# A change to a kernel

A Trainium2 kernel in raw Bass. Each change is traced through the code before it is run; then its result is given, and at the end why.

## The inputs

From the reference program:

~~~python
kernel_name = 'mk_xattn_ffn_d2_seqx_r8_2cc354'
~~~

The reference program's inputs, by name, type and shape:

~~~text
x: float32 [2, 512, 128]
ctx_1024: float32 [2, 77, 128]
L0_xattn_Wq: float32 [128, 128]
L0_xattn_bq: float32 [128]
L0_xattn_Wk: float32 [128, 128]
L0_xattn_bk: float32 [128]
L0_xattn_Wv: float32 [128, 128]
L0_xattn_bv: float32 [128]
L0_xattn_scale: float32 [1, 1, 128]
L0_ffn_Wr: float32 [8, 128]
L0_ffn_W1: float32 [8, 512, 128]
L0_ffn_W2: float32 [8, 128, 256]
L1_xattn_Wq: float32 [128, 128]
L1_xattn_Wkv: float32 [128, 256]
L1_ffn_W1: float32 [512, 128]
L1_ffn_b1: float32 [512]
L1_ffn_W2: float32 [128, 512]
L1_ffn_b2: float32 [128]
~~~

## The kernel

This version passes the check below. Parts that the changes do not touch are left out, as marked.

~~~python
import concourse.bass as bass
from concourse import mybir
from contextlib import ExitStack
import numpy as np
P = 128
B, N_TOK, C = 2, 512, 128
CTX = 77
HEADS = 16
HEAD_DIM = C // HEADS
EXPERTS, FFN = 8, 256
TILES = N_TOK // P
CHUNKS_PER_EXPERT = FFN // P
CHUNKS = EXPERTS * CHUNKS_PER_EXPERT
FF1 = 4 * C
FF1_CHUNKS = FF1 // P
KV_COLS = C + HEADS
W2_LAG = 3
CATCH_UP = 11
TAIL_WARM = [14, 6, 12, 4, 6]
WARM = [4, 0, 9, 2, 8, 2]
RAW = 4
FOCUS_EPS = 1e-6
LN_EPS = 1e-5
PACK = {}
_at = 0
for _name, _width in (("scale_bq", 2), ("ctxT", B * CTX), ("Wkv0", 2 * C), ("ident", C), ("Wq0", C),
                      ("Wkv1", 2 * C), ("Wq1T", C), ("WrT", EXPERTS), ("b1", FF1_CHUNKS), ("b2", 1),
                      ("kv_mask", KV_COLS), ("iota", EXPERTS)):
    PACK[_name] = (_at, _at + _width)
    _at += _width
PACK_COLS = _at
FIRST_COLS = PACK["Wq0"][1]
ROW_COLS = B * 2 * C
def build(nc, x, pack, rows, w1, w2, ternary_w, out):
    f32, f32r, u32 = mybir.dt.float32, mybir.dt.float32r, mybir.dt.uint32
    ALU, ACT, AX = mybir.AluOpType, mybir.ActivationFunctionType, mybir.AxisListType
    ctx = ExitStack()
    with ctx:
        def sb(name, shape, dt=f32):
            return ctx.enter_context(nc.sbuf_tensor(name, shape, dt))
        def sem(name):
            return ctx.enter_context(nc.semaphore(name))
        def bank(name):
            return ctx.enter_context(nc.psum_tensor(name, [P, 512], f32))
        def per_half(name, shape, dt=f32):
            return [sb(f"{name}_{h}", shape, dt) for h in range(B)]
        small = sb("small", [P, PACK_COLS])
        row_sb = sb("row_sb", [1, ROW_COLS])
        w1_raw = sb("w1_raw", [P, RAW, 2 * FFN])
        w2_raw = sb("w2_raw", [P, RAW, CHUNKS_PER_EXPERT, C])
        tw_raw = sb("tw_raw", [P, 2, FF1])
        x_in = per_half("x_in", [P, TILES, C])
        def packed(name):
            a, b = PACK[name]
            return small[:, a:b]
# ... lines 56 to 61 left out
        tern = sb("tern", [P, 2, FF1], f32r)
# ... lines 63 to 93 left out
        LN = range(8)
# ... lines 95 to 138 left out
        yT = q_six
        SG, SW, AB, HL = 3, 3, 3, 4
# ... lines 141 to 146 left out
        gelu = [q_relu[0], q_relu[1], q_sq[0], q_sq[1]]
        gelu_hi, gelu_lo = hid_hi, hid_lo
# ... lines 149 to 153 left out
        side1 = bank("side1")
        y_ps = [spread_ps, side0]
# ... lines 156 to 160 left out
        small_in, rest_in, rows_in, tw_in = sem("small_in"), sem("rest_in"), sem("rows_in"), sem("tw_in")
# ... lines 162 to 186 left out
        xn2_hi_ready, xn2T_ready, xn2_lo_ready = sem("xn2_hi_ready"), sem("xn2T_ready"), sem("xn2_lo_ready")
        logits_ready, logits_read, gap_ready, gap_tanh_ready = (
            sem("logits_ready"), sem("logits_read"), sem("gap_ready"), sem("gap_tanh_ready"))
        route_ready, routeT_ps_ready, routeT_ready = (
            sem("route_ready"), sem("routeT_ps_ready"), sem("routeT_ready"))
        spread_ready, route_b_ready = sem("spread_ready"), sem("route_b_ready")
        gate_ready, val_ready = sem("gate_ready"), sem("val_ready")
        silu_ready, gated_ready, hid_ready = sem("silu_ready"), sem("gated_ready"), sem("hid_ready")
        hid_hi_ready, hid_lo_ready, w2_done = sem("hid_hi_ready"), sem("hid_lo_ready"), sem("w2_done")
        acc_ready, moeT_ready, moe_ps_ready, x2_ready = (
            sem("acc_ready"), sem("moeT_ready"), sem("moe_ps_ready"), sem("x2_ready"))
        xn3T_ready, score_ps_ready, s_shift_ready, s_exp_ready = (
            sem("xn3T_ready"), sem("score_ps_ready"), sem("s_shift_ready"), sem("s_exp_ready"))
        probsT_ps_ready, probsT_ready = sem("probsT_ps_ready"), sem("probsT_ready")
        att1_ps_ready, x3_ready = sem("att1_ps_ready"), sem("x3_ready")
        xn4_hi_ready, xn4_lo_ready = sem("xn4_hi_ready"), sem("xn4_lo_ready")
        ff_ps_ready, gelu_ready, gelu_hi_ready, gelu_lo_ready = (
            sem("ff_ps_ready"), sem("gelu_ready"), sem("gelu_hi_ready"), sem("gelu_lo_ready"))
        y_ps_ready, y_ready, y_stored = sem("y_ps_ready"), sem("y_ready"), sem("y_stored")
        dve_chain, act_chain, pool_chain = sem("dve_chain"), sem("act_chain"), sem("pool_chain")
        def ln_index(layer, h, which):
            return 4 * layer + 2 * h + which
        def rests(n):
            return {2: [], 3: [0], 4: [1], 5: [2, 3]}.get(n, [n - 2] if n > 5 else [])
        block = ctx.enter_context(nc.Block())
        @block.sync
        def _(sp_q):
            sp_q.dma_start(row_sb[:, :], rows).then_inc(rows_in, 16)
            sp_q.dma_start(x_in[0][:, :, :], x[0].rearrange("(p t) c -> p t c", t=TILES)).then_inc(x_loaded[0], 16)
            sp_q.dma_start(small[:, 0:FIRST_COLS], pack[:, 0:FIRST_COLS]).then_inc(small_in, 16)
            sp_q.dma_start(x_in[1][:, :, :], x[1].rearrange("(p t) c -> p t c", t=TILES)).then_inc(x_loaded[1], 16)
            sp_q.dma_start(small[:, FIRST_COLS:], pack[:, FIRST_COLS:]).then_inc(rest_in, 16)
            for e in range(EXPERTS):
                if e >= RAW:
                    sp_q.wait_ge(w_lo_ready, 2 * (e - RAW) + 2)
                sp_q.dma_start(w1_raw[:, e % RAW, :], w1[:, e, :]).then_inc(w1_in[e], 16)
                sp_q.dma_start(w2_raw[:, e % RAW, :, :], w2[:, e, :, :]).then_inc(w2_in[e], 16)
                if e == RAW - 1:
                    sp_q.dma_start(tw_raw[:, :, :], ternary_w).then_inc(tw_in, 16)
            for h in range(B):
                sp_q.wait_ge(y_ready, h + 1)
                sp_q.dma_start(out[:, h, :], yT[h][:, :]).then_inc(y_stored, 16)
            sp_q.wait_ge(y_stored, 16 * B)
        @block.gpsimd
        def _(pool):
            nc.gpsimd.memset(ones[:, :], 1.0).then_inc(ones_set, 1)
            nc.gpsimd.memset(half_power[:, :], 0.5).then_inc(powers_set, 1)
            nc.gpsimd.memset(neg_half_power[:, :], -0.5).then_inc(powers_set, 1)
            nc.gpsimd.memset(v_ones[:, :, C:KV_COLS], 1.0).then_inc(v_ones_set, 1)
            pool.wait_ge(powers_set, 2)
            def rstd(i):
                pool.wait_ge(var_ready[i], 1)
                nc.gpsimd.tensor_tensor(ln_rstd[i][:, :], ln_var[i][:, :], neg_half_power[:, 0:TILES],
                                        ALU.pow).then_inc(rstd_ready[i], 1)
            def k_root():
                pool.wait_ge(k_ratio_ready, 1)
                nc.gpsimd.tensor_tensor(k_factor[:, :], k_ratio[:, :], half_power[0:CTX, 0:B],
                                        ALU.pow).then_inc(k_factor_ready, 1)
            def q_root(h):
                pool.wait_ge(q_ratio_ready, h + 1)
                nc.gpsimd.tensor_tensor(q_inv[h][:, :], q_ratio[h][:, :], half_power[:, 0:TILES],
                                        ALU.pow).then_inc(q_inv_ready, 1)
            def w1_rest(e):
                pool.wait_ge(w_hi_ready, 2 * e + 1)
                nc.gpsimd.tensor_tensor(w1_lo[:, e, :], w1_raw[:, e % RAW, :], w1_hi[:, e, :].bitcast(f32),
                                        ALU.subtract).then_inc(w_lo_ready, 1)
            def w2_rest(e):
                pool.wait_ge(w_hi_ready, 2 * e + 2)
                nc.gpsimd.tensor_tensor(w2_lo[:, e, :, :], w2_raw[:, e % RAW, :, :], w2_hi[:, e, :, :].bitcast(f32),
                                        ALU.subtract).then_inc(w_lo_ready, 1)
            def weigh(n):
                pool.wait_ge(gated_ready, n + 1)
                pool.wait_ge(route_b_ready, n // CHUNKS_PER_EXPERT + 1)
                if n >= AB:
                    pool.wait_ge(hid_lo_ready, n - AB + 1)
                nc.gpsimd.tensor_tensor(hid[n % AB][:, :], gated[n % SW][:, :],
                                        route_b[(n // CHUNKS_PER_EXPERT) % 2][:, :],
                                        ALU.mult).then_inc(hid_ready, 1)
            def ff_round(h, c):
                k = FF1_CHUNKS * h + c
                pool.wait_ge(gelu_ready, k + 1)
                if h:
                    pool.wait_ge(y_ps_ready, h)
                else:
                    pool.wait_ge(w2_done, B * CHUNKS - HL + c + 1)
                nc.gpsimd.tensor_scalar(gelu_hi[c][:, :], gelu[c][:, :], 1.0, 0.0, ALU.mult, ALU.add).then_inc(gelu_hi_ready, 1)
            rstd(ln_index(0, 0, 0))
            w1_rest(0)
            w2_rest(0)
            k_root()
            w1_rest(1)
            w2_rest(1)
            rstd(ln_index(0, 1, 0))
            q_root(0)
# ... lines 281 to 287 left out
            for e in range(5, 8):
                w1_rest(e)
                w2_rest(e)
            for n in range(B * CHUNKS - 1):
                weigh(n)
                if n == 2:
                    q_root(1)
                if n == 7:
                    rstd(ln_index(0, 1, 1))
                if n == 22:
                    rstd(ln_index(1, 0, 0))
            rstd(ln_index(1, 1, 0))
            rstd(ln_index(1, 0, 1))
            ff_round(0, 0)
            ff_round(0, 1)
            rstd(ln_index(1, 1, 1))
            ff_round(0, 2)
            ff_round(0, 3)
            for c in range(FF1_CHUNKS):
                ff_round(1, c)
        @block.scalar
        def _(act):
            def w_hi(e):
                act.wait_ge(w1_in[e], 16)
                nc.scalar.activation(w1_hi[:, e, :], w1_raw[:, e % RAW, :], ACT.Copy).then_inc(w_hi_ready, 1)
                act.wait_ge(w2_in[e], 16)
                nc.scalar.activation(w2_hi[:, e, :, :], w2_raw[:, e % RAW, :, :], ACT.Copy).then_inc(w_hi_ready, 1)
            def softplus():
                act.wait_ge(small_in, 16)
                a, _b = PACK["scale_bq"]
                nc.scalar.activation(sp_abs[:, :], small[:, a:a + 1], ACT.Abs).then_inc(act_chain, 1)
                act.wait_ge(act_chain, 1)
                nc.scalar.activation(sp_exp[:, :], sp_abs[:, :], ACT.Exp, scale=-1.0).then_inc(act_chain, 1)
                act.wait_ge(act_chain, 2)
                nc.scalar.activation(sp_ln[:, :], sp_exp[:, :], ACT.Ln, bias=1.0).then_inc(sp_ln_ready, 1)
            def k_squares(src, dst, ready, row, done):
                act.wait_ge(ready, 1)
                for b in range(B):
                    nc.scalar.activation(dst[:, b, :], src[:, b, :], ACT.Square,
                                         accum_out=k_sums[:, row, b:b + 1]).then_inc(done, 1)
            def ctx1_reads():
                act.wait_ge(k1T_ps_ready, 1)
                nc.scalar.activation(k1T[:, :], val_ps[0][:, 0:B * CTX], ACT.Copy).then_inc(k1T_ready, 1)
                act.wait_ge(v1_ps_ready, 1)
                nc.scalar.activation(v1[:, :, :], val_ps[1][0:CTX, 0:B * C].rearrange("p (b c) -> p b c", b=B),
                                     ACT.Copy).then_inc(v1_ready, 1)
            def wqk_read():
                act.wait_ge(wqk_ps_ready, 1)
                nc.scalar.activation(wq_k1T[:, :], val_ps[0][:, 0:B * CTX], ACT.Copy).then_inc(wqk_ready, 1)
            def abs_sums():
                act.wait_ge(tw_in, 16)
                for i in range(2):
                    if i:
                        act.wait_ge(abs_ready, i)
                    nc.scalar.activation(below[:, :], tw_raw[:, i, :], ACT.Abs,
                                         accum_out=abs_sum[:, i:i + 1]).then_inc(abs_ready, 1)
            def copy_T(dst, src, i, done):
                act.wait_ge(lnT_ps_ready[i], 1)
                nc.scalar.activation(dst[:, :], src[:, :], ACT.Copy).then_inc(done, 1)
            def q_first(h):
                act.wait_ge(q_ps_ready, h + 1)
                act.wait_ge(sp_ready, 1)
                nc.scalar.activation(q_relu[h][:, :], q_ps[h][:, :], ACT.Relu, bias=bq_inv_sp[:, :],
                                     scale=inv_sp[:, :]).then_inc(q_relu_ready, 1)
            def q_square(h):
                act.wait_ge(q_relu_ready, h + 1)
                nc.scalar.activation(q_sq[h][:, :], q_relu[h][:, :], ACT.Square, bias=eps_inv_sp[:, :]).then_inc(q_sq_ready, 1)
            def q_sixth(h):
                act.wait_ge(q_cube_ready, h + 1)
                nc.scalar.activation(q_six[h][:, :], q_cube[h][:, :], ACT.Square).then_inc(q_six_ready, 1)
            def xn2_columns(h):
                if h:
                    act.wait_ge(xn2_lo_ready, h)
                    act.wait_ge(logits_ready, h)
                copy_T(xn2T, side0, ln_index(0, h, 1), xn2T_ready)
                nc.scalar.activation(xn2_hi[h][:, :], side0[:, :], ACT.Copy).then_inc(xn2_hi_ready, 1)
            def keep_att0():
                act.wait_ge(att0_ps_ready, 2)
                act.wait_ge(q_sums_ready, 2)
                for bank_sb, bank_ps, cols in zip(att0_in[1], att0_ps[1], (P + 2 * KV_COLS, 2 * KV_COLS)):
                    nc.scalar.activation(bank_sb[:, 0:cols], bank_ps[:, 0:cols], ACT.Copy).then_inc(att0_kept, 1)
            def route_tanh(h):
                act.wait_ge(gap_ready, h + 1)
                nc.scalar.activation(gap_tanh[h][:, :], gap[h][:, :], ACT.Tanh, scale=0.5).then_inc(gap_tanh_ready, 1)
            def silu(n):
                act.wait_ge(gate_ready, n + 1)
                if n >= SG:
                    act.wait_ge(gated_ready, n - SG + 1)
                nc.scalar.activation(silu_g[n % SG][:, :], gate_ps[n % 2][:, :], ACT.Silu).then_inc(silu_ready, 1)
            def read_spread(g):
                act.wait_ge(spread_ready, g + 1)
                if g >= 2:
                    act.wait_ge(hid_ready, CHUNKS_PER_EXPERT * (g - 1))
                nc.scalar.activation(route_b[g % 2][:, :], spread_ps[:, :], ACT.Copy).then_inc(route_b_ready, 1)
            def hid_round(n):
                act.wait_ge(hid_ready, n + 1)
                if n >= HL:
                    act.wait_ge(w2_done, n - HL + 1)
                nc.scalar.activation(hid_hi[n % HL][:, :], hid[n % AB][:, :], ACT.Copy).then_inc(hid_hi_ready, 1)
            def read_acc(h):
                act.wait_ge(acc_ready, h + 1)
                nc.scalar.activation(moeT[h][:, :], acc_ps[:, :], ACT.Copy).then_inc(moeT_ready, 1)
            def softmax_exp(h):
                act.wait_ge(s_shift_ready, h + 1)
                nc.scalar.activation(s_exp[h][:, :, :], s_shift[h][:, :, :], ACT.Exp,
                                     scale=float(1.0 / np.sqrt(C))).then_inc(s_exp_ready, 1)
            def read_probsT(h):
                act.wait_ge(probsT_ps_ready, h + 1)
                nc.scalar.activation(probsT[h][:, :], side1[0:CTX, :], ACT.Copy).then_inc(probsT_ready, 1)
            def ff_gelu(h, c):
                k = FF1_CHUNKS * h + c
                act.wait_ge(ff_ps_ready, k + 1)
                if h:
                    act.wait_ge(gelu_lo_ready, k - FF1_CHUNKS + 1)
                a, _b = PACK["b1"]
                nc.scalar.activation(gelu[c][:, :], ff_ps[c][:, :], ACT.Gelu,
                                     bias=small[:, a + c:a + c + 1]).then_inc(gelu_ready, 1)
            def finish_last():
                act.wait_ge(y_ps_ready, B)
                a, b = PACK["b2"]
                nc.scalar.activation(yT[B - 1][:, :], y_ps[B - 1][:, :], ACT.Identity,
                                     bias=small[:, a:b]).then_inc(y_ready, 1)
            nc.scalar.preload_act_table_set("natural_log_exp_and_others")
            softplus()
            nc.scalar.preload_act_table_set("silu_and_others")
            w_hi(0)
            copy_T(xn1T[0], side0, ln_index(0, 0, 0), xn1T_ready)
            k_squares(k_div, k_sq, k_div_ready, 0, k_sq_ready)
            q_first(0)
            k_squares(k_cube, k_six, k_cube_ready, 1, k_six_ready)
            q_square(0)
            w_hi(1)
# ... lines 420 to 434 left out
            route_tanh(0)
            for n in range(B * CHUNKS):
                if n == CHUNKS + W2_LAG:
                    read_acc(0)
                silu(n)
# ... lines 440 to 475 left out
        def _(dve):
            links = [0]
            def link(ins):
                links[0] += 1
                ins.then_inc(dve_chain, 1)
                dve.wait_ge(dve_chain, links[0])
            def ln_sums(src, i):
                for t in range(TILES):
                    last = nc.vector.bn_stats(ln_stats[i][:, t, :], src[:, t, :])
                link(last)
            def ln_var_sum(i):
                for t in range(TILES):
                    last = nc.vector.bn_aggr(ln_mv[i][:, t, :], ln_stats[i][:, t, :])
                link(last)
                nc.vector.tensor_scalar(ln_var[i][:, :], ln_mv[i][:, :, 1], LN_EPS, None, ALU.add).then_inc(var_ready[i], 1)
            def ln_begin(src, i):
                ln_sums(src, i)
                ln_var_sum(i)
            def ln_end(src, i):
                dve.wait_ge(rstd_ready[i], 1)
                for t in range(TILES):
                    nc.vector.tensor_scalar(ln_out[i][:, t, :], src[:, t, :], ln_mv[i][:, t, 0:1],
                                            ln_rstd[i][:, t:t + 1], ALU.subtract, ALU.mult).then_inc(ln_ready[i], 1)
            def softplus_end():
                dve.wait_ge(small_in, 16)
                dve.wait_ge(sp_ln_ready, 1)
                a, b = PACK["scale_bq"]
                link(nc.vector.scalar_tensor_tensor(out=sp[:, :], in0=small[:, a:a + 1], scalar=0.0, in1=sp_ln[:, :],
                                                    op0=ALU.max, op1=ALU.add))
                link(nc.vector.reciprocal(inv_sp[:, :], sp[:, :]))
                nc.vector.tensor_scalar(inv_diag[:, :], ident, inv_sp[:, :], None, ALU.mult).then_inc(inv_diag_ready, 1)
                nc.vector.tensor_scalar(eps_inv_sp[:, :], inv_sp[:, :], FOCUS_EPS, None, ALU.mult)
                nc.vector.tensor_tensor(bq_inv_sp[:, :], inv_sp[:, :], small[:, a + 1:b], ALU.mult).then_inc(sp_ready, 1)
            def keys_first():
                dve.wait_ge(kv_ps_ready, 1)
# ... lines 511 to 517 left out
            def keys_cube():
                dve.wait_ge(k_sq_ready, B)
                nc.vector.tensor_tensor(k_cube[:, :, :], k_sq[:, :, :], k_div[:, :, :], ALU.mult).then_inc(k_cube_ready, 1)
            def keys_ratio():
                dve.wait_ge(k_six_ready, B)
                link(nc.vector.reciprocal(k_rec[:, :], k_sums[:, 1, :]))
                nc.vector.tensor_tensor(k_ratio[:, :], k_sums[:, 0, :], k_rec[:, :], ALU.mult).then_inc(k_ratio_ready, 1)
            def keys_end():
                dve.wait_ge(k_factor_ready, 1)
                for b in range(B):
                    last = nc.vector.tensor_scalar(k_feat[:, b, :], k_cube[:, b, :], k_factor[:, b:b + 1], None, ALU.mult)
                last.then_inc(k_feat_ready, 1)
            def kv_mask():
                dve.wait_ge(kvh_ps_ready, 1)
                dve.wait_ge(rest_in, 16)
                nc.vector.tensor_tensor(kv_heads[:, :, :],
                                        acc_ps[:, 0:B * KV_COLS].rearrange("p (b c) -> p b c", b=B),
                                        packed("kv_mask").unsqueeze(1).broadcast_to([P, B, KV_COLS]),
                                        ALU.mult).then_inc(kvh_ready, 1)
            def select_round():
                nc.vector.tensor_tensor(select[:, :, :],
                                        ident[0:2 * EXPERTS, 0:EXPERTS].unsqueeze(2).broadcast_to([2 * EXPERTS, EXPERTS, P]),
                                        ident[0:2 * EXPERTS, EXPERTS:2 * EXPERTS].unsqueeze(2).broadcast_to([2 * EXPERTS, EXPERTS, P]),
                                        ALU.add).then_inc(select_ready, 1)
            def q_third(h):
                dve.wait_ge(q_sq_ready, h + 1)
                nc.vector.scalar_tensor_tensor(out=q_cube[h][:, :], in0=q_relu[h][:, :], scalar=eps_inv_sp[:, :],
                                               in1=q_sq[h][:, :], op0=ALU.add, op1=ALU.mult).then_inc(q_cube_ready, 1)
            def att0_begin(h):
                dve.wait_ge(q_sums_ready, h + 1)
                if h:
                    dve.wait_ge(att0_kept, 2)
                link(nc.vector.reciprocal(q_rec[h][:, :], att0_in[h][0][:, 0:TILES]))
                nc.vector.tensor_tensor(q_ratio[h][:, :], att0_in[h][0][:, TILES:2 * TILES], q_rec[h][:, :],
                                        ALU.mult).then_inc(q_ratio_ready, 1)
# ... lines 553 to 574 left out
            def xn2_rest(h):
                dve.wait_ge(xn2T_ready, h + 1)
                dve.wait_ge(xn2_hi_ready, h + 1)
                nc.vector.tensor_tensor(xn2_lo[h][:, :], xn2T[:, :], xn2_hi[h][:, :].bitcast(f32),
                                        ALU.subtract).then_inc(xn2_lo_ready, 1)
# ... lines 580 to 609 left out
            def route_T(h):
                dve.wait_ge(routeT_ps_ready, h + 1)
                nc.vector.tensor_copy(routeT[h][:, :], side1[0:2 * EXPERTS, :]).then_inc(routeT_ready, 1)
            def hidden(n):
                dve.wait_ge(val_ready, n + 1)
                dve.wait_ge(silu_ready, n + 1)
                if n >= SW:
                    dve.wait_ge(hid_ready, n - SW + 1)
                nc.vector.tensor_tensor(gated[n % SW][:, :], val_ps[n % 2][:, :], silu_g[n % SG][:, :],
                                        ALU.mult).then_inc(gated_ready, 1)
            def weigh_last(n):
                dve.wait_ge(gated_ready, n + 1)
                dve.wait_ge(route_b_ready, n // CHUNKS_PER_EXPERT + 1)
                dve.wait_ge(hid_ready, n)
                dve.wait_ge(hid_lo_ready, n - AB + 1)
                nc.vector.tensor_tensor(hid[n % AB][:, :], gated[n % SW][:, :],
                                        route_b[(n // CHUNKS_PER_EXPERT) % 2][:, :],
                                        ALU.mult).then_inc(hid_ready, 1)
            def hidden_rest(n):
                dve.wait_ge(hid_hi_ready, n + 1)
                if n >= HL:
                    dve.wait_ge(w2_done, n - HL + 1)
                nc.vector.tensor_tensor(hid_lo[n % HL][:, :], hid[n % AB][:, :], hid_hi[n % HL][:, :].bitcast(f32),
                                        ALU.subtract).then_inc(hid_lo_ready, 1)
            def thresholds():
                dve.wait_ge(abs_ps_ready, 1)
                link(nc.vector.tensor_scalar(t_scale[:, :], side0[:, 0:2], 1.0 / (FF1 * C), 1e-8, ALU.mult, ALU.max))
                nc.vector.tensor_scalar(t_hi[:, :], t_scale[:, :], 0.5, None, ALU.mult)
                link(nc.vector.tensor_scalar(t_lo[:, :], t_scale[:, :], -0.5, None, ALU.mult))
            def ternary(i):
                if i:
                    dve.wait_ge(tern_ready, i)
                link(nc.vector.tensor_scalar(below[:, :], tw_raw[:, i, :], t_lo[:, i:i + 1], None, ALU.is_lt))
                nc.vector.scalar_tensor_tensor(out=tern[:, i, :], in0=tw_raw[:, i, :], scalar=t_hi[:, i:i + 1],
                                               in1=below[:, :], op0=ALU.is_gt, op1=ALU.subtract).then_inc(tern_ready, 1)
            def add_moe(h):
                dve.wait_ge(moe_ps_ready, h + 1)
                nc.vector.tensor_tensor(x2[h][:, :, :], layer1_ps[h][:, :].rearrange("p (t c) -> p t c", t=TILES),
                                        x1[h][:, :, :], ALU.add).then_inc(x2_ready, 1)
                dve.wait_ge(x2_ready, h + 1)
            def softmax_shift(h):
                dve.wait_ge(score_ps_ready, h + 1)
                sc = layer1_ps[h][:, 0:TILES * CTX].rearrange("p (t k) -> p t k", t=TILES)
                link(nc.vector.tensor_reduce(s_max[h][:, :], sc, AX.X, ALU.max))
                nc.vector.tensor_tensor(s_shift[h][:, :, :], sc, s_max[h][:, :].unsqueeze(2).broadcast_to([P, TILES, CTX]),
                                        ALU.subtract).then_inc(s_shift_ready, 1)
            def softmax_sum(h):
                dve.wait_ge(s_exp_ready, h + 1)
                link(nc.vector.tensor_reduce(s_sum[h][:, :], s_exp[h][:, :, :], AX.X, ALU.add))
                link(nc.vector.reciprocal(s_inv[h][:, :], s_sum[h][:, :]))
            def add_att1(h):
                dve.wait_ge(att1_ps_ready, h + 1)
                for t in range(TILES):
                    nc.vector.scalar_tensor_tensor(out=x3[h][:, t, :], in0=layer1_ps[h][:, t * P:(t + 1) * P],
                                                   scalar=s_inv[h][:, t:t + 1], in1=x2[h][:, t, :],
                                                   op0=ALU.mult, op1=ALU.add).then_inc(x3_ready, 1)
                dve.wait_ge(x3_ready, TILES * (h + 1))
            def xn4_rest(h):
                dve.wait_ge(xn4_hi_ready, h + 1)
                nc.vector.tensor_tensor(xn4_lo[h][:, :], layer1_ps[h][:, :], xn4_hi[h][:, :].bitcast(f32),
                                        ALU.subtract).then_inc(xn4_lo_ready, 1)
            def ff_rest(h, c):
                k = FF1_CHUNKS * h + c
                dve.wait_ge(gelu_hi_ready, k + 1)
                nc.vector.tensor_tensor(gelu_lo[c][:, :], gelu[c][:, :], gelu_hi[c][:, :].bitcast(f32),
                                        ALU.subtract).then_inc(gelu_lo_ready, 1)
            def finish_first():
                dve.wait_ge(y_ps_ready, 1)
                a, b = PACK["b2"]
                nc.vector.tensor_scalar(yT[0][:, :], y_ps[0][:, :], small[:, a:b], None, ALU.add).then_inc(y_ready, 1)
            dve.wait_ge(x_loaded[0], 16)
            ln_begin(x_in[0], ln_index(0, 0, 0))
            softplus_end()
            ln_end(x_in[0], ln_index(0, 0, 0))
            keys_first()
            keys_cube()
            dve.wait_ge(x_loaded[1], 16)
            ln_begin(x_in[1], ln_index(0, 1, 0))
            keys_ratio()
# ... lines 689 to 701 left out
            route_weights(0)
            for n in range(B * CHUNKS):
                hidden(n)
                if n == 0:
# ... lines 706 to 738 left out
                if n == 23:
                    ln_var_sum(ln_index(1, 0, 0))
                if n == 24:
                    ln_end(x2[0], ln_index(1, 0, 0))
                if n == 29:
                    softmax_shift(0)
            weigh_last(B * CHUNKS - 1)
            hidden_rest(B * CHUNKS - 2)
            hidden_rest(B * CHUNKS - 1)
            add_moe(1)
            ln_begin(x2[1], ln_index(1, 1, 0))
            softmax_sum(0)
            add_att1(0)
            ln_end(x2[1], ln_index(1, 1, 0))
            ln_begin(x3[0], ln_index(1, 0, 1))
            softmax_shift(1)
            ln_end(x3[0], ln_index(1, 0, 1))
            softmax_sum(1)
            xn4_rest(0)
            add_att1(1)
            ln_begin(x3[1], ln_index(1, 1, 1))
            ff_rest(0, 0)
            ff_rest(0, 1)
            ln_end(x3[1], ln_index(1, 1, 1))
            ff_rest(0, 2)
            xn4_rest(1)
            ff_rest(0, 3)
            finish_first()
            for c in range(FF1_CHUNKS):
                ff_rest(1, c)
        @block.tensor
        def _(pe):
            def ln_T(dst, i):
                for t in range(TILES):
                    pe.wait_ge(ln_ready[i], t + 1)
                    last = nc.tensor.transpose(dst[:, t * P:(t + 1) * P], ln_out[i][:, t, :], ident)
                last.then_inc(lnT_ps_ready[i], 1)
            def keep_warm(ps, passes):
                for _ in range(passes):
                    nc.tensor.matmul(ps[:, 0:P], ones[:, :], ones[:, :], start=True, stop=True)
            def bias_rows():
                pe.wait_ge(rows_in, 16)
                nc.tensor.matmul(gate_ps[0][0:CTX, :], ones[0:1, 0:CTX], row_sb[:, :], start=True, stop=False)
            def inverse_row():
                pe.wait_ge(inv_diag_ready, 1)
                nc.tensor.matmul(gate_ps[1][0:CTX, 0:C], ones[:, 0:CTX], inv_diag[:, :],
                                 start=True, stop=True).then_inc(inv_row_ps_ready, 1)
            def ctx0_keys_values():
                a, b = PACK["Wkv0"]
                pe.wait_ge(small_in, 16)
                for i in range(B):
                    last = nc.tensor.matmul(gate_ps[0][0:CTX, i * 2 * C:(i + 1) * 2 * C], ctxT[:, i * CTX:(i + 1) * CTX],
                                            small[:, a:b], start=False, stop=(i == B - 1))
                last.then_inc(kv_ps_ready, 1)
            def ctx1_keys_values():
                a, _b = PACK["Wkv1"]
                pe.wait_ge(rest_in, 16)
                nc.tensor.matmul(val_ps[0][:, 0:B * CTX], small[:, a:a + C], ctxT, start=True, stop=True).then_inc(k1T_ps_ready, 1)
                for i in range(B):
                    last = nc.tensor.matmul(val_ps[1][0:CTX, i * C:(i + 1) * C], ctxT[:, i * CTX:(i + 1) * CTX],
                                            small[:, a + C:a + 2 * C], start=True, stop=True)
                last.then_inc(v1_ps_ready, 1)
            def ctx1_wq_keys():
                pe.wait_ge(k1T_ready, 1)
                nc.tensor.matmul(val_ps[0][:, 0:B * CTX], packed("Wq1T"), k1T[:, :], start=True, stop=True).then_inc(wqk_ps_ready, 1)
            def head_sums():
                pe.wait_ge(k_feat_ready, 1)
# ... lines 806 to 810 left out
                last.then_inc(kvh_ps_ready, 1)
            def q_project(h):
                pe.wait_ge(xn1T_ready, h + 1)
                if h:
                    pe.wait_ge(k_div_ready, 1)
                nc.tensor.matmul(q_ps[h][:, :], packed("Wq0"), xn1T[h][:, :], start=True, stop=True).then_inc(q_ps_ready, 1)
            def sum_squares(h):
                pe.wait_ge(q_sq_ready, h + 1)
                if h:
                    pe.wait_ge(kvh_ready, 1)
                else:
                    pe.wait_ge(xn1T_ready, 1)
                for t in range(TILES):
                    nc.tensor.matmul(att0_ps[h][0][:, t:t + 1], q_sq[h][:, t * P:(t + 1) * P], ones[:, 0:1],
                                     start=True, stop=True)
            def sum_sixths(h):
                pe.wait_ge(q_six_ready, h + 1)
                for t in range(TILES):
                    last = nc.tensor.matmul(att0_ps[h][0][:, TILES + t:TILES + t + 1], q_six[h][:, t * P:(t + 1) * P],
                                            ones[:, 0:1], start=True, stop=True)
                last.then_inc(q_sums_ready, 1)
# ... lines 832 to 864 left out
            def spread(g):
                h, e = divmod(g, EXPERTS)
                pe.wait_ge(routeT_ready, h + 1)
                pe.wait_ge(select_ready, 1)
                if g:
                    pe.wait_ge(route_b_ready, g)
                else:
                    pe.wait_ge(att0_kept, 2)
                nc.tensor.matmul(spread_ps[:, :], select[:, e, :], routeT[h][:, :], start=True, stop=True).then_inc(spread_ready, 1)
            def up(n, h, e):
                c = n % CHUNKS_PER_EXPERT
                gate, val = gate_ps[n % 2][:, :], val_ps[n % 2][:, :]
                for ps, col, done in ((gate, FFN + c * P, gate_ready), (val, c * P, val_ready)):
# ... lines 878 to 882 left out
                    pe.wait_ge(xn2_lo_ready, h + 1)
                    nc.tensor.matmul(ps, hi, xn2_lo[h][:, :], start=False, stop=True).then_inc(done, 1)
            def chunk_up(n):
                h, j = divmod(n, CHUNKS)
# ... lines 887 to 899 left out
            def downs(n):
                if n == CATCH_UP:
                    return [n - W2_LAG - 1, n - W2_LAG]
                lag = W2_LAG + 1 if n < CATCH_UP else W2_LAG
                return [n - lag] if n >= lag else []
            def chunk_down(m):
                h, j = divmod(m, CHUNKS)
                e, c = divmod(j, CHUNKS_PER_EXPERT)
                if m == 0:
                    pe.wait_ge(att0_kept, 2)
                if j == 0 and h:
                    pe.wait_ge(moeT_ready, h)
                pe.wait_ge(hid_lo_ready, m + 1)
                hi, lo = hid_hi[m % HL][:, :], hid_lo[m % HL][:, :]
                nc.tensor.matmul(acc_ps[:, :], w2_lo[:, e, c, :], hi, start=(j == 0), stop=False)
                nc.tensor.matmul(acc_ps[:, :], w2_hi[:, e, c, :], lo, start=False, stop=False)
                nc.tensor.matmul(acc_ps[:, :], w2_hi[:, e, c, :], hi, start=False, stop=(j == CHUNKS - 1)).then_inc(w2_done, 1)
                if j == CHUNKS - 1:
                    pe.wait_ge(w2_done, m + 1)
                    pe.sem_inc(acc_ready, 1)
            def ternary_sum():
                pe.wait_ge(abs_ready, 2)
                pe.wait_ge(xn2T_ready, B)
                nc.tensor.matmul(side0[:, 0:2], ones[:, :], abs_sum[:, :], start=True, stop=True).then_inc(abs_ps_ready, 1)
            def moe_turn(h):
                pe.wait_ge(moeT_ready, h + 1)
                if h == 0:
                    pe.wait_ge(tern_ready, 1)
                for t in range(TILES):
                    last = nc.tensor.transpose(layer1_ps[h][:, t * P:(t + 1) * P], moeT[h][:, t * P:(t + 1) * P], ident)
                last.then_inc(moe_ps_ready, 1)
            def scores(h):
                pe.wait_ge(xn3T_ready, h + 1)
                pe.wait_ge(x2_ready, h + 1)
                pe.wait_ge(wqk_ready, 1)
                for t in range(TILES):
                    last = nc.tensor.matmul(layer1_ps[h][:, t * CTX:(t + 1) * CTX], xn3T[h][:, t * P:(t + 1) * P],
                                            wq_k1T[:, h * CTX:(h + 1) * CTX], start=True, stop=True)
                last.then_inc(score_ps_ready, 1)
            def probs_turn(h):
                pe.wait_ge(s_exp_ready, h + 1)
                for t in range(TILES):
                    last = nc.tensor.transpose(side1[0:CTX, t * P:(t + 1) * P], s_exp[h][:, t, :], ident)
                last.then_inc(probsT_ps_ready, 1)
            def att1_products(h):
                pe.wait_ge(probsT_ready, h + 1)
                for t in range(TILES):
                    last = nc.tensor.matmul(layer1_ps[h][:, t * C:(t + 1) * C], probsT[h][:, t * P:(t + 1) * P], v1[:, h, :],
                                            start=True, stop=True)
                last.then_inc(att1_ps_ready, 1)
            def residual_T(h):
                pe.wait_ge(x3_ready, TILES * (h + 1))
                if h == 0:
                    pe.wait_ge(route_b_ready, B * EXPERTS)
                else:
                    pe.wait_ge(xn4_lo_ready, h)
                for t in range(TILES):
                    nc.tensor.matmul(y_ps[h][:, t * P:(t + 1) * P], x3[h][:, t, :], ident, start=(t == 0), stop=False,
                                     skip_group_check=True)
            def ff_up_hi(h):
                pe.wait_ge(xn4_hi_ready, h + 1)
                pe.wait_ge(tern_ready, 2)
                for c in range(FF1_CHUNKS):
                    if h:
                        pe.wait_ge(gelu_ready, c + 1)
                    elif c == 0:
                        pe.wait_ge(silu_ready, B * CHUNKS)
                    elif c == 2:
                        pe.wait_ge(gated_ready, B * CHUNKS)
                    nc.tensor.matmul(ff_ps[c][:, :], tern[:, 0, c * P:(c + 1) * P], xn4_hi[h][:, :],
                                     start=True, stop=False)
            def ff_up_lo(h):
                pe.wait_ge(xn4_lo_ready, h + 1)
                for c in range(FF1_CHUNKS):
                    nc.tensor.matmul(ff_ps[c][:, :], tern[:, 0, c * P:(c + 1) * P], xn4_lo[h][:, :],
                                     start=False, stop=True).then_inc(ff_ps_ready, 1)
            def ff_down(h, c):
                pe.wait_ge(gelu_lo_ready, FF1_CHUNKS * h + c + 1)
                w = tern[:, 1, c * P:(c + 1) * P]
                nc.tensor.matmul(y_ps[h][:, :], w, gelu_lo[c][:, :], start=False, stop=False, skip_group_check=True)
                last = nc.tensor.matmul(y_ps[h][:, :], w, gelu_hi[c][:, :], start=False, stop=(c == FF1_CHUNKS - 1),
                                        skip_group_check=True)
                if c == FF1_CHUNKS - 1:
                    last.then_inc(y_ps_ready, 1)
            pe.wait_ge(ones_set, 1)
            keep_warm(acc_ps, WARM[0])
            bias_rows()
            keep_warm(acc_ps, WARM[1])
            ctx0_keys_values()
            inverse_row()
            ln_T(side0, ln_index(0, 0, 0))
            ctx1_keys_values()
            q_project(0)
            keep_warm(spread_ps, WARM[2])
            sum_squares(0)
            sum_sixths(0)
            head_sums()
            att0_products(0)
            ln_T(spread_ps, ln_index(0, 1, 0))
            pe.wait_ge(v1_ready, 1)
            keep_warm(val_ps[1], WARM[3])
            q_project(1)
            ctx1_wq_keys()
            keep_warm(val_ps[1], WARM[4])
            sum_squares(1)
            att0_products(1)
            pe.wait_ge(att0_read, 1)
            ln_T(side0, ln_index(0, 0, 1))
            sum_sixths(1)
            keep_warm(val_ps[1], WARM[5])
            router(0)
            for n in range(B * CHUNKS):
                chunk_up(n)
                if n == 1:
# ... lines 1014 to 1035 left out
                if n == 26:
                    pe.wait_ge(routeT_ready, 2)
                    ln_T(side1, ln_index(1, 0, 0))
                if n == 28:
                    scores(0)
            chunk_down(B * CHUNKS - 3)
            chunk_down(B * CHUNKS - 2)
            probs_turn(0)
            chunk_down(B * CHUNKS - 1)
            moe_turn(1)
            att1_products(0)
            pe.wait_ge(silu_ready, B * CHUNKS)
            keep_warm(gate_ps[0], TAIL_WARM[0])
            pe.wait_ge(probsT_ready, 1)
            ln_T(side1, ln_index(1, 1, 0))
            residual_T(0)
            scores(1)
            keep_warm(gate_ps[0], TAIL_WARM[1])
            probs_turn(1)
            ln_T(side0, ln_index(1, 0, 1))
            att1_products(1)
            ff_up_hi(0)
            ff_up_lo(0)
            residual_T(1)
            pe.wait_ge(probsT_ready, 2)
            keep_warm(side1, TAIL_WARM[2])
            ff_down(0, 0)
            ff_down(0, 1)
            ln_T(acc_ps, ln_index(1, 1, 1))
            keep_warm(side1, TAIL_WARM[3])
            ff_up_hi(1)
            ff_down(0, 2)
            ff_up_lo(1)
            ff_down(0, 3)
            keep_warm(side1, TAIL_WARM[4])
            for c in range(FF1_CHUNKS):
                ff_down(1, c)
def kernel(x, ctx_1024, L0_xattn_Wq, L0_xattn_bq, L0_xattn_Wk, L0_xattn_bk, L0_xattn_Wv, L0_xattn_bv,
           L0_xattn_scale, L0_ffn_Wr, L0_ffn_W1, L0_ffn_W2, L1_xattn_Wq, L1_xattn_Wkv, L1_ffn_W1,
           L1_ffn_b1, L1_ffn_W2, L1_ffn_b2):
    import concourse.bacc as bacc
    from concourse.bass_utils import run_bass_kernel_spmd
    f = np.float32
    a = [np.asarray(v) for v in (ctx_1024, L0_xattn_Wq, L0_xattn_bq, L0_xattn_Wk, L0_xattn_bk, L0_xattn_Wv,
                                 L0_xattn_bv, L0_xattn_scale, L0_ffn_Wr, L0_ffn_W1, L0_ffn_W2, L1_xattn_Wq,
                                 L1_xattn_Wkv, L1_ffn_W1, L1_ffn_b1, L1_ffn_W2, L1_ffn_b2)]
    ctx_, wq0, bq, wk0, bk, wv0, bv, scale, wr, w1, w2, wq1, wkv1, tw1, b1, tw2, b2 = a
    head = np.arange(C) // HEAD_DIM
    kv_mask = np.concatenate([head[:, None] == head[None, :], head[:, None] == np.arange(HEADS)[None, :]], 1).astype(f)
    iota = np.tile(np.arange(EXPERTS, dtype=f), (P, 1))
    parts = {
        "ctxT": ctx_.reshape(B * CTX, C).T, "Wkv0": np.concatenate([wk0, wv0], 1), "Wq0": wq0,
        "scale_bq": np.stack([scale.reshape(C), bq], 1), "ident": np.eye(C, dtype=f), "Wkv1": wkv1, "Wq1T": wq1.T,
        "WrT": wr.T, "b1": b1.reshape(FF1_CHUNKS, P).T, "b2": b2.reshape(C, 1), "kv_mask": kv_mask, "iota": iota,
    }
    arrays = {
        "x": np.ascontiguousarray(np.asarray(x)),
        "pack": np.ascontiguousarray(np.concatenate([parts[k] for k in PACK], 1)),
        "rows": np.concatenate([bk, bv, bk, bv]).reshape(1, ROW_COLS),
        "w1": np.ascontiguousarray(w1.transpose(2, 0, 1)),
        "w2": np.ascontiguousarray(w2.reshape(EXPERTS, C, CHUNKS_PER_EXPERT, P).transpose(3, 0, 2, 1)),
        "ternary_w": np.ascontiguousarray(np.stack([tw1.T, tw2.reshape(C, FF1_CHUNKS, P).transpose(2, 1, 0).reshape(P, FF1)], 1)),
    }
    nc = bacc.Bacc("TRN2", target_bir_lowering=False, num_devices=1)
    args = [nc.dram_tensor(n, v.shape, mybir.dt.from_np(v.dtype), kind="ExternalInput").ap() for n, v in arrays.items()]
    out = nc.dram_tensor("out", (P, B, N_TOK), mybir.dt.float32, kind="ExternalOutput").ap()
    build(nc, *args, out)
    r = run_bass_kernel_spmd(nc, [arrays], core_ids=[0])
    got = np.asarray(r.results[0]["out"])
    return np.ascontiguousarray(got.reshape(C, B, TILES, P).transpose(1, 3, 2, 0).reshape(B, N_TOK, C))
~~~

## The check

Each version is built for the chip and then run in the instruction-level simulator with its race detector on. The run must end, and the outputs must be finite and agree with the reference within bounds. A version can fail by a data race, a semaphore race, a deadlock, NaN or inf, wrong values, a read of memory that it has not written, or a refusal by the build. The simulator fills memory that was never written with NaN and refuses most reads of bytes that still belong to an earlier tile.

## Change 1, to the kernel above

~~~diff
--- before.py
+++ after.py
@@ -16,8 +16,8 @@
 KV_COLS = C + HEADS
 W2_LAG = 3
 CATCH_UP = 11
-TAIL_WARM = [14, 6, 12, 4, 6]
-WARM = [4, 0, 9, 2, 8, 2]
+TAIL_WARM = [14, 4, 12, 4]
+WARM = [5, 0, 6, 2, 8, 2]
 RAW = 4
 FOCUS_EPS = 1e-6
 LN_EPS = 1e-5
@@ -193,8 +193,8 @@
         gate_ready, val_ready = sem("gate_ready"), sem("val_ready")
         silu_ready, gated_ready, hid_ready = sem("silu_ready"), sem("gated_ready"), sem("hid_ready")
         hid_hi_ready, hid_lo_ready, w2_done = sem("hid_hi_ready"), sem("hid_lo_ready"), sem("w2_done")
-        acc_ready, moeT_ready, moe_ps_ready, x2_ready = (
-            sem("acc_ready"), sem("moeT_ready"), sem("moe_ps_ready"), sem("x2_ready"))
+        moeT_ready, moe_ps_ready, x2_ready = (
+            sem("moeT_ready"), sem("moe_ps_ready"), sem("x2_ready"))
         xn3T_ready, score_ps_ready, s_shift_ready, s_exp_ready = (
             sem("xn3T_ready"), sem("score_ps_ready"), sem("s_shift_ready"), sem("s_exp_ready"))
         probsT_ps_ready, probsT_ready = sem("probsT_ps_ready"), sem("probsT_ready")
@@ -211,7 +211,6 @@
         block = ctx.enter_context(nc.Block())
         @block.sync
         def _(sp_q):
-            sp_q.dma_start(row_sb[:, :], rows).then_inc(rows_in, 16)
             sp_q.dma_start(x_in[0][:, :, :], x[0].rearrange("(p t) c -> p t c", t=TILES)).then_inc(x_loaded[0], 16)
             sp_q.dma_start(small[:, 0:FIRST_COLS], pack[:, 0:FIRST_COLS]).then_inc(small_in, 16)
             sp_q.dma_start(x_in[1][:, :, :], x[1].rearrange("(p t) c -> p t c", t=TILES)).then_inc(x_loaded[1], 16)
@@ -262,13 +261,9 @@
                 nc.gpsimd.tensor_tensor(hid[n % AB][:, :], gated[n % SW][:, :],
                                         route_b[(n // CHUNKS_PER_EXPERT) % 2][:, :],
                                         ALU.mult).then_inc(hid_ready, 1)
-            def ff_round(h, c):
-                k = FF1_CHUNKS * h + c
-                pool.wait_ge(gelu_ready, k + 1)
-                if h:
-                    pool.wait_ge(y_ps_ready, h)
-                else:
-                    pool.wait_ge(w2_done, B * CHUNKS - HL + c + 1)
+            def ff_round(c):
+                pool.wait_ge(gelu_ready, c + 1)
+                pool.wait_ge(w2_done, B * CHUNKS - HL + c + 1)
                 nc.gpsimd.tensor_scalar(gelu_hi[c][:, :], gelu[c][:, :], 1.0, 0.0, ALU.mult, ALU.add).then_inc(gelu_hi_ready, 1)
             rstd(ln_index(0, 0, 0))
             w1_rest(0)
@@ -298,13 +293,10 @@
                     rstd(ln_index(1, 0, 0))
             rstd(ln_index(1, 1, 0))
             rstd(ln_index(1, 0, 1))
-            ff_round(0, 0)
-            ff_round(0, 1)
+            ff_round(0)
             rstd(ln_index(1, 1, 1))
-            ff_round(0, 2)
-            ff_round(0, 3)
-            for c in range(FF1_CHUNKS):
-                ff_round(1, c)
+            for c in range(1, FF1_CHUNKS):
+                ff_round(c)
         @block.scalar
         def _(act):
             def w_hi(e):
@@ -385,7 +377,7 @@
                     act.wait_ge(w2_done, n - HL + 1)
                 nc.scalar.activation(hid_hi[n % HL][:, :], hid[n % AB][:, :], ACT.Copy).then_inc(hid_hi_ready, 1)
             def read_acc(h):
-                act.wait_ge(acc_ready, h + 1)
+                act.wait_ge(w2_done, CHUNKS * (h + 1))
                 nc.scalar.activation(moeT[h][:, :], acc_ps[:, :], ACT.Copy).then_inc(moeT_ready, 1)
             def softmax_exp(h):
                 act.wait_ge(s_shift_ready, h + 1)
@@ -407,6 +399,7 @@
                 a, b = PACK["b2"]
                 nc.scalar.activation(yT[B - 1][:, :], y_ps[B - 1][:, :], ACT.Identity,
                                      bias=small[:, a:b]).then_inc(y_ready, 1)
+            act.dma_start(row_sb[:, :], rows).then_inc(rows_in, 16)
             nc.scalar.preload_act_table_set("natural_log_exp_and_others")
             softplus()
             nc.scalar.preload_act_table_set("silu_and_others")
@@ -668,9 +661,8 @@
                 dve.wait_ge(xn4_hi_ready, h + 1)
                 nc.vector.tensor_tensor(xn4_lo[h][:, :], layer1_ps[h][:, :], xn4_hi[h][:, :].bitcast(f32),
                                         ALU.subtract).then_inc(xn4_lo_ready, 1)
-            def ff_rest(h, c):
-                k = FF1_CHUNKS * h + c
-                dve.wait_ge(gelu_hi_ready, k + 1)
+            def ff_rest(c):
+                dve.wait_ge(gelu_hi_ready, c + 1)
                 nc.vector.tensor_tensor(gelu_lo[c][:, :], gelu[c][:, :], gelu_hi[c][:, :].bitcast(f32),
                                         ALU.subtract).then_inc(gelu_lo_ready, 1)
             def finish_first():
@@ -745,9 +737,9 @@
             weigh_last(B * CHUNKS - 1)
             hidden_rest(B * CHUNKS - 2)
             hidden_rest(B * CHUNKS - 1)
+            softmax_sum(0)
             add_moe(1)
             ln_begin(x2[1], ln_index(1, 1, 0))
-            softmax_sum(0)
             add_att1(0)
             ln_end(x2[1], ln_index(1, 1, 0))
             ln_begin(x3[0], ln_index(1, 0, 1))
@@ -757,15 +749,13 @@
             xn4_rest(0)
             add_att1(1)
             ln_begin(x3[1], ln_index(1, 1, 1))
-            ff_rest(0, 0)
-            ff_rest(0, 1)
+            ff_rest(0)
             ln_end(x3[1], ln_index(1, 1, 1))
-            ff_rest(0, 2)
+            ff_rest(1)
+            ff_rest(2)
             xn4_rest(1)
-            ff_rest(0, 3)
+            ff_rest(3)
             finish_first()
-            for c in range(FF1_CHUNKS):
-                ff_rest(1, c)
         @block.tensor
         def _(pe):
             def ln_T(dst, i):
@@ -914,9 +904,6 @@
                 nc.tensor.matmul(acc_ps[:, :], w2_lo[:, e, c, :], hi, start=(j == 0), stop=False)
                 nc.tensor.matmul(acc_ps[:, :], w2_hi[:, e, c, :], lo, start=False, stop=False)
                 nc.tensor.matmul(acc_ps[:, :], w2_hi[:, e, c, :], hi, start=False, stop=(j == CHUNKS - 1)).then_inc(w2_done, 1)
-                if j == CHUNKS - 1:
-                    pe.wait_ge(w2_done, m + 1)
-                    pe.sem_inc(acc_ready, 1)
             def ternary_sum():
                 pe.wait_ge(abs_ready, 2)
                 pe.wait_ge(xn2T_ready, B)
@@ -973,12 +960,18 @@
                 for c in range(FF1_CHUNKS):
                     nc.tensor.matmul(ff_ps[c][:, :], tern[:, 0, c * P:(c + 1) * P], xn4_lo[h][:, :],
                                      start=False, stop=True).then_inc(ff_ps_ready, 1)
-            def ff_down(h, c):
-                pe.wait_ge(gelu_lo_ready, FF1_CHUNKS * h + c + 1)
+            def ff_down(c):
+                pe.wait_ge(gelu_lo_ready, c + 1)
                 w = tern[:, 1, c * P:(c + 1) * P]
-                nc.tensor.matmul(y_ps[h][:, :], w, gelu_lo[c][:, :], start=False, stop=False, skip_group_check=True)
-                last = nc.tensor.matmul(y_ps[h][:, :], w, gelu_hi[c][:, :], start=False, stop=(c == FF1_CHUNKS - 1),
+                nc.tensor.matmul(y_ps[0][:, :], w, gelu_lo[c][:, :], start=False, stop=False, skip_group_check=True)
+                last = nc.tensor.matmul(y_ps[0][:, :], w, gelu_hi[c][:, :], start=False, stop=(c == FF1_CHUNKS - 1),
                                         skip_group_check=True)
+                if c == FF1_CHUNKS - 1:
+                    last.then_inc(y_ps_ready, 1)
+            def ff_down_last(c):
+                pe.wait_ge(gelu_ready, FF1_CHUNKS + c + 1)
+                last = nc.tensor.matmul(y_ps[1][:, :], tern[:, 1, c * P:(c + 1) * P].bitcast(f32), gelu[c][:, :],
+                                        start=False, stop=(c == FF1_CHUNKS - 1), skip_group_check=True)
                 if c == FF1_CHUNKS - 1:
                     last.then_inc(y_ps_ready, 1)
             pe.wait_ge(ones_set, 1)
@@ -988,8 +981,8 @@
             ctx0_keys_values()
             inverse_row()
             ln_T(side0, ln_index(0, 0, 0))
+            q_project(0)
             ctx1_keys_values()
-            q_project(0)
             keep_warm(spread_ps, WARM[2])
             sum_squares(0)
             sum_sixths(0)
@@ -1048,8 +1041,8 @@
             keep_warm(gate_ps[0], TAIL_WARM[0])
             pe.wait_ge(probsT_ready, 1)
             ln_T(side1, ln_index(1, 1, 0))
+            scores(1)
             residual_T(0)
-            scores(1)
             keep_warm(gate_ps[0], TAIL_WARM[1])
             probs_turn(1)
             ln_T(side0, ln_index(1, 0, 1))
@@ -1059,17 +1052,16 @@
             residual_T(1)
             pe.wait_ge(probsT_ready, 2)
             keep_warm(side1, TAIL_WARM[2])
-            ff_down(0, 0)
-            ff_down(0, 1)
+            ff_down(0)
             ln_T(acc_ps, ln_index(1, 1, 1))
+            ff_down(1)
             keep_warm(side1, TAIL_WARM[3])
             ff_up_hi(1)
-            ff_down(0, 2)
             ff_up_lo(1)
-            ff_down(0, 3)
-            keep_warm(side1, TAIL_WARM[4])
+            ff_down(2)
+            ff_down(3)
             for c in range(FF1_CHUNKS):
-                ff_down(1, c)
+                ff_down_last(c)
 def kernel(x, ctx_1024, L0_xattn_Wq, L0_xattn_bq, L0_xattn_Wk, L0_xattn_bk, L0_xattn_Wv, L0_xattn_bv,
            L0_xattn_scale, L0_ffn_Wr, L0_ffn_W1, L0_ffn_W2, L1_xattn_Wq, L1_xattn_Wkv, L1_ffn_W1,
            L1_ffn_b1, L1_ffn_W2, L1_ffn_b2):
~~~

### Trace

1. Diff, in order.
 - `TAIL_WARM` has four entries and `WARM` changes its counts.
 - `acc_ready` is removed from the declarations.
 - The `row_sb` load leaves the SP queue and is issued first on ACT (`rows_in`).
 - Pool: `ff_round(c)` serves h=0 only, the `y_ps_ready` wait goes, and `rstd(1,1,1)` comes after `ff_round(0)`.
 - ACT: `read_acc` waits on `w2_done`.
 - DVE: `ff_rest(c)` serves h=0 only, `softmax_sum(0)` precedes `add_moe(1)`, the tail is reordered, and nothing follows `finish_first()`.
 - PE: the wait and `sem_inc` of `acc_ready` go, and `ff_down(c)` writes `y_ps[0]`. A new `ff_down_last(c)` writes `y_ps[1]` from `gelu[c]` and `tern...bitcast(f32)`. `q_project(0)` precedes `ctx1_keys_values`, `scores(1)` precedes `residual_T(0)`, and the tail is reordered.

2. Warm counts. The calls printed use `TAIL_WARM[0..3]`, and the call with `[4]` is deleted. `WARM` keeps six entries. The extra pass writes `acc_ps` from `ones` after `ones_set`. No index is out of range.

3. `row_sb`. `bias_rows` waits for `rows_in` 16, the full increment of one DMA, which an HWDGE queue such as ACT may issue. No ACT instruction before it waits, so it cannot block. Closed.

4. Does `read_acc` see a finished accumulation? CHUNKS = 16. Every `chunk_down` adds one to `w2_done` on its third matmul, so value 16 means m=15 and value 32 means m=31. The Trainium skill's PSUM page states that matmuls complete in program order and that an engine-attached increment fires on completion. `chunk_down(16)` waits for `moeT_ready` 1 before writing `acc_ps`, and `moe_turn(1)` waits for `moeT_ready` 2. The deleted PE wait protected nothing else. Closed.

5. `q_project(0)` earlier. It reads `Wq0`, whose end is `FIRST_COLS`, so `small_in` covers it, and that was awaited in `ctx0_keys_values`. It also waits for `xn1T_ready` 1. The bank of `q_ps[0]` is in an omitted declaration. The old sequence ran the ctx1 matmuls into `val_ps` and then `q_project(0)` with no wait for the ctx1 readers, which a shared bank would not have survived. With distinct banks the swap is harmless. `ctx1_keys_values` still has its own `rest_in` wait.

6. `softmax_sum(0)` earlier: can DVE block? It needs `s_exp_ready` 1, which needs `s_shift_ready` 1 from n == 29. PE already runs `probs_turn(0)`, with the same wait, before `chunk_down(31)`, so ACT must do that exp before `w2_done` 32 and before anything in `add_moe(1)`. No cycle. `s_inv[0]` is linked before `add_att1(0)`, and `link` counts by trace order, so `dve_chain` stays consistent.

7. `scores(1)` before `residual_T(0)`. It waits for `xn3T_ready` 2 and `x2_ready` 2. `add_moe(1)` and `ln_end(x2[1])` do not need `residual_T(0)`. `x2_ready` 2 also means the earlier contents of `layer1_ps[1]` were read. `residual_T(0)` keeps `x3_ready` 4 and `route_b_ready` 16 for `spread_ps`. Closed.

8. Tail for h=0. `ff_round(c)` waits for `w2_done` 29, 30, 31, 32 for c = 0..3. `hid_hi[c]` was last used by chunk 28+c, and 28 % 4 = 0, so slots match. `ff_rest(c)` waits for `gelu_hi_ready` c+1, which carries the same protection to `hid_lo[c]`. On Pool, `rstd(1,1,1)` waits for a variance that DVE makes before `ff_rest(0)`. `ff_rest(0)` needs only `ff_round(0)`, and `ln_end(1,1,1)` needs that rstd. PE's `ln_T(acc_ps, ...)` follows `ff_down(0)`, and `ff_down(1)` needs `ff_rest(1)`, which needs `gelu_ready` 2. `ff_up_lo(1)` needs `xn4_rest(1)`, after `ff_rest(2)`. The ACT call tail is omitted, but the waits before `ln_T` are weaker than they were. No cycle appears in the printed lines.

9. `gelu[c]` reuse. `ff_gelu(1, c)` waits for `gelu_lo_ready` c+1. That follows the DVE read and, through `gelu_hi_ready`, the Pool read. PE never reads `gelu` for h=0. `ff_down_last(c)` waits for `gelu_ready` 5..8, and each buffer is then written no more. Closed.

10. `ff_down_last` operands. The ternary matrix is exact values -1, 0, 1 written as f32r, and the bitcast gives f32 against the gelu buffers, which alias `q_relu` and `q_sq`. `y_ps[1]` is `side0`, opened by `residual_T(1)` with start at t=0. All four calls use start=False and the last stops. `last` carries the increment that makes `y_ps_ready` 2. The values are right.

11. The end: who increments `y_ready`? `finish_first` on DVE does, after `y_ps_ready` 1, and `finish_last` on ACT does, after `y_ps_ready` 2. SP runs `sp_q.wait_ge(y_ready, h + 1)` and for h=0 stores `yT[0]` at value 1. Can ACT supply that first increment?

12. In the old code `ff_down(1, c)` waited for `gelu_lo_ready` 5..8, incremented by `ff_rest(1, c)`, which DVE issued after `finish_first()`. DVE is strict FIFO, so `y_ps_ready` 2 implied that `finish_first` had run, and ACT's increment was always second.

13. In the new code the chain to `finish_last` is `y_ps_ready` 2, `ff_down_last(3)`, `gelu_ready` 8, `ff_gelu(1, 3)`, `gelu_lo_ready` 4, `ff_rest(3)`. On DVE `ff_rest(3)` comes before `finish_first()`, not after it. PE's `ff_down(3)` makes `y_ps_ready` 1, and PE proceeds to `ff_down_last` without waiting for any DVE result after that. `finish_last` itself waits only for `y_ps_ready` B.

14. Schedule: DVE is late with `finish_first`; PE finishes `ff_down_last(3)`; ACT writes `yT[1]` and makes `y_ready` 1. SP passes its first wait and stores `yT[0]`, which still holds `q_six` data. In usual timing DVE comes first, since four fp32 matmuls lie between, but no line enforces it. The wait for 1 can therefore be met by either of two unordered increments on two engines. `weigh_last` has `dve.wait_ge(hid_ready, n)` for exactly this need on `hid_ready`; `y_ready` has no such line.

15. Weighing. Bank use, buffer reuse, dependency cycles and values close on the printed lines. The removed `ff_rest(1, c)` calls also carried the order between the two `y_ready` increments. The unordered store read of `yT[0]` is a consequence of the same gap, so the ambiguous wait on `y_ready` ranks first. Only an unseen wait in ACT's tail could restore the order, and none is printed. The forecast is a semaphore race reported on `y_ready`.

Verdict before the run: it fails with a semaphore race (chance of passing: 7 in 100).

### Result

The version failed with a semaphore race.

~~~text
SemaphoreRace: Activation (I-643) increments semaphore 234:y_ready from 1 to 2 and is not ordered after SP (I-78)'s wait for it >= 1, which can be met by DVE (I-1191) (incremented it to 1) and also by this update: on hardware the wait may pass after either.
~~~

## Trying a fix

Steps 11 to 14 found it: I-643 is `finish_last` on Activation, I-1191 is `finish_first` on DVE, and I-78 is SP's wait for `y_ready` 1. A repair must order ACT's increment after DVE's; a wait in `finish_last` does that and keeps the shortened tail.

~~~diff
--- before.py
+++ after.py
@@ -397,4 +397,5 @@
             def finish_last():
                 act.wait_ge(y_ps_ready, B)
+                act.wait_ge(y_ready, B - 1)
                 a, b = PACK["b2"]
                 nc.scalar.activation(yT[B - 1][:, :], y_ps[B - 1][:, :], ACT.Identity,
~~~

With B = 2, ACT now waits for `y_ready` 1, which only DVE can supply, so ACT's increment follows the one that SP's wait counts. `finish_first` needs `y_ps_ready` 1 and earlier DVE work, none of it dependent on `finish_last`, so no cycle arises. Of the other printed semaphores of the new tail only `hid_ready` mixes two incrementing engines, and `weigh_last` has its wait for that. The remaining risk is a second fault hidden behind the race, for instance in the left-out bank declarations or ACT's call tail. Chance of passing: 92 in 100.

The patched version passed the check.

The run confirms that ordering ACT's increment after DVE's removes the race, with no deadlock and with values in bounds; the patched version was not run on a chip. The patch cures the fault. It gives up one overlap: `finish_last` may no longer start its write of `yT[1]` before `finish_first` is done. Everything that the change set out to do stays. The "must" before the patch was too strict: ordering ACT's increment after SP's wait for 1, or giving each half its own semaphore, would also remove the race.

## Why change 1 failed

The rule behind the message: for a wait for at least a count, an increment that the wait did not count and that could also meet it must be ordered after that wait, or after the increments that it counted. ACT's increment was ordered after neither. Before the change, `ff_down(1, c)` waited for `gelu_lo_ready` 5 to 8, made by DVE after `finish_first()`, which kept the order.

On a chip, an ACT increment arriving first would let SP store `yT[0]` with old `q_six` data. The timing is unlikely, with four matmuls between, but no line forbids it (not run).

The trace in hindsight. Steps 11 to 14 decided it, and they hold. The recounted numbers hold too: `w2_done` 29 to 32, `gelu_ready` 5 to 8, `gelu_lo_ready` 4. Step 5 inferred distinct banks for `q_ps[0]` and `val_ps` without their declarations, and step 8 lacked ACT's call tail. The result settles step 15's doubt about an unseen ordering wait in that tail: none restored the order. The patched version adds only one wait on `y_ready`, so the other reorderings passed this check as well.

To carry over. When a change removes a wait on an engine's later work, look for semaphores with producers on two engines whose increment order hung on that wait. A consumer that reads the count as "the first producer is done" is safe with that order, or with the second increment ordered after the consumer's wait, or with a semaphore per producer.
